# A change to a kernel

A Trainium2 kernel in raw Bass for eight cores. Each change is traced through the code before it is run; then its result is given, and at the end why.

## The inputs

From the reference program:

~~~python
kernel_name = 'mk_macaron_d1_jaxref_2048_7c9bac'
def setup_inputs(seed: int = 0):
    np.random.seed(seed)
    _w = jnp.asarray
    def _L0_attn_setup():
        import jax, jax.numpy as jnp
        import numpy as np
        import math
        EMBED_DIM = 2048
        NUM_HEADS = 32
        GROUPS = 4
        HEAD_DIM = EMBED_DIM // NUM_HEADS
        HPG = NUM_HEADS // GROUPS
        key = jax.random.key(seed)
        k_x, k_wq, k_bq, k_wkv, k_bkv = jax.random.split(key, 5)
        B, L = (4, 4096)
        scale = 1.0 / math.sqrt(EMBED_DIM)
        return {'x': jax.random.normal(k_x, (B, L, EMBED_DIM), dtype=jnp.float32), 'Wq': jax.random.normal(k_wq, (EMBED_DIM, EMBED_DIM), dtype=jnp.float32) * scale, 'bq': jax.random.normal(k_bq, (EMBED_DIM,), dtype=jnp.float32) * 0.01, 'Wkv': jax.random.normal(k_wkv, (EMBED_DIM, 2 * HEAD_DIM * GROUPS), dtype=jnp.float32) * scale, 'bkv': jax.random.normal(k_bkv, (2 * HEAD_DIM * GROUPS,), dtype=jnp.float32) * 0.01}
    _L0_attn_in = _L0_attn_setup()
    def _L0_ffn_setup():
        import jax, jax.numpy as jnp
        import numpy as np
        ZERO_POINT = 128.0
        def _dequant(wq, scale):
            return (wq.astype(jnp.float32) - ZERO_POINT) * scale[:, None]
        key = jax.random.key(seed)
        ks = jax.random.split(key, 7)
        H, I = (2048, 8192)
        B, S = (2, 2048)
        hidden_state = jax.random.normal(ks[0], (B, S, H), dtype=jnp.float32)
        gate_w = jax.random.randint(ks[1], (I, H), 0, 256, dtype=jnp.int32)
        up_w = jax.random.randint(ks[2], (I, H), 0, 256, dtype=jnp.int32)
        down_w = jax.random.randint(ks[3], (H, I), 0, 256, dtype=jnp.int32)
        gate_scale = jax.random.uniform(ks[4], (I,), dtype=jnp.float32) * 0.02
        up_scale = jax.random.uniform(ks[5], (I,), dtype=jnp.float32) * 0.02
        down_scale = jax.random.uniform(ks[6], (H,), dtype=jnp.float32) * 0.02
        return {'hidden_state': hidden_state, 'gate_w': gate_w, 'gate_scale': gate_scale, 'up_w': up_w, 'up_scale': up_scale, 'down_w': down_w, 'down_scale': down_scale}
    _L0_ffn_in = _L0_ffn_setup()
    _d = {
        "L0_attn_x": _L0_attn_in["x"],
        "L0_attn_Wq": _L0_attn_in["Wq"],
        "L0_attn_bq": _L0_attn_in["bq"],
        "L0_attn_Wkv": _L0_attn_in["Wkv"],
        "L0_attn_bkv": _L0_attn_in["bkv"],
        "L0_ffn_gate_w": _L0_ffn_in["gate_w"],
        "L0_ffn_gate_scale": _L0_ffn_in["gate_scale"],
        "L0_ffn_up_w": _L0_ffn_in["up_w"],
        "L0_ffn_up_scale": _L0_ffn_in["up_scale"],
        "L0_ffn_down_w": _L0_ffn_in["down_w"],
        "L0_ffn_down_scale": _L0_ffn_in["down_scale"],
    }
    _x0 = _d["L0_attn_x"]
    _d["L0_attn_x"] = jax.random.normal(jax.random.fold_in(jax.random.key(seed), 1), (1, 16384, 2048), dtype=_x0.dtype)
    del _x0
    return _d
~~~

## The kernel

This version passes the check below. Parts that the changes do not touch are left out, as marked.

~~~python
import contextlib
import numpy as np
import concourse.bass as bass
import concourse.mybir as mybir
from concourse.bass_utils import run_bass_kernel_spmd
F32 = mybir.dt.float32
BF16 = mybir.dt.bfloat16
F16 = mybir.dt.float16
I32 = mybir.dt.int32
AF = mybir.ActivationFunctionType
ALU = mybir.AluOpType
N_CORES = 8
T, D, I, G, HD = 2048, 2048, 8192, 4, 64
TT = 1024
HT = TT // 2
KB = D // 128
NCK = 4
IB = I // 128 // NCK
NP = IB // 2
SLAB = 16 * 128
CST = 3 * NP
NS = NCK * CST
# ... lines 23 to 49 left out
def set_number(f, c, w):
    return f * NS + c * CST + w
def kept_in(s):
# ... lines 53 to 59 stand in the diff
    return s // NS == kept_in(s)
INT_ORDER = {s: n for n, s in enumerate(s for s in range(4 * NS) if from_ints(s))}
LOADS, INT_LOADS, STORES = {}, {}, {}
for _s in range(4 * NS):
# ... lines 64 to 67 left out
def sums_done(s):
# ... lines 69 to 71 left out
    return 64 * c + 48 + 2 * (w - 2 * NP + 1), 32 * c + 16 + 2 * (w - 2 * NP + 1)
# ... lines 73 to 75 left out
def in_ffn(n):
    return n in (1, 2, 5)
# ... lines 78 to 90 stand in the diff
    for _half in range(2):
        for _u in range(32):
            if (_n, _half) != (4, 0):
                _count[_u % x_ring(_n)] += 16
                X_LOADS[_n, _half, _u] = _count[_u % x_ring(_n)]
Y_ORDER = {1: 0, 2: 1, 5: 2}
# ... lines 97 to 125 left out
def build_program():
    nc = bass.Bass("TRN2", target_bir_lowering=False)
    d_x = nc.dram_tensor("x", [2, KB, 128, TT], F32, kind="ExternalInput").ap()
# ... lines 129 to 134 left out
    d_at = nc.dram_tensor("at", [2, GH, TT], F32, kind="Internal").ap()
    with contextlib.ExitStack() as stack:
        e = stack.enter_context
        Z = e(nc.sbuf_tensor("Z", [128, 112 * HT], BF16))
        WS = e(nc.sbuf_tensor("WS", [128, 3 * SETW], BF16))
        STG = e(nc.sbuf_tensor("STG", [128, 3 * 1024], F32))
        SG = e(nc.sbuf_tensor("SG", [128, 7 * HT], F32))
        RES = e(nc.sbuf_tensor("RES", [128, NR * TT], F32))
        MR = e(nc.sbuf_tensor("MR", [128, 2 * TT], F32))
        CON = e(nc.sbuf_tensor("CON", [128, CON_N], F32))
        PS = e(nc.psum_tensor("PS", [128, 4096], F32))
        zb, ws, stg, sg, res, mr, con, ps = (X[:] for X in (Z, WS, STG, SG, RES, MR, CON, PS))
        zh = Z[:].bitcast(F16)
        zf = Z[:].bitcast(F32)
# ... lines 149 to 151 left out
        ones = con[:, C_ONE:C_ONE + 128]
        ab = stg[:, 0:2 * TT]
        sem = {}
        for name in ("cld cds x00 x01 x02 x03 x04 x05 x06 x07 xi0 xi1 xad xa0 xa1 xa2 xa3 "
                     "wlh0 wlh1 wlh2 wli0 wli1 wli2 cvt wst0 wst1 wst2 wld0 wld1 wld2 "
# ... lines 157 to 163 stand in the diff
            return zh[:, o:o + HT]
        def ya(n, k, t):
            o = (0 if n == 2 else 56 * HT) + k * TT + t * HT
            return zb[:, o:o + HT]
        def hc(q, j):
            o = 56 * HT + (j * 7 + q) * HT
# ... lines 170 to 173 left out
        def vv_ap(a, g):
            o = (32 if a == 0 else 96) * 256 + g * TT
            return zf[:, o:o + TT]
        def x0_ap(k, t):
            if k < 14:
                o = 56 * 256 + k * TT + t * HT
                return zf[:, o:o + HT]
            o = (k - 14) * TT + t * HT
            return res[:, o:o + HT]
# ... lines 183 to 199 stand in the diff
            return stg[:, (e % 2) * TT:(e % 2 + 1) * TT]
        def y_ap(n, u):
            o = 4 * TT + (u % 4) * HT
            return (stg_h if for_ffn(n) else stg_b)[:, o:o + HT]
        def y_mem(n, u):
            k, t = unit(n, 1, u)
# ... lines 206 to 209 left out
        def mean(t):
            return mr[:, t * HT:(t + 1) * HT]
        def rstd(t):
            return mr[:, TT + t * HT:TT + (t + 1) * HT]
# ... lines 214 to 224 left out
        def bank(b):
            return ps[:, b * HT:(b + 1) * HT]
# ... lines 227 to 230 left out
        def res_ap(q, t0, t1):
            o = (q % NR) * TT
            return res[:, o + t0 * HT:o + t1 * HT]
# ... lines 234 to 238 left out
        with nc.Block() as block:
            @block.sync
            def _(sync):
                def x_load(n, half, u):
# ... lines 243 to 246 left out
                            sync.wait_ge(sem["ls1"], 32 * n + u - r + 1)
                            sync.wait_ge(sem["lsq"], 32 * n + u - r + 1)
                        else:
                            sync.wait_ge(sem["lny"], 32 * n + u - r + 1)
                    elif half == 0:
                        sync.wait_ge(sem["lny"], 32 * n)
# ... lines 253 to 255 left out
                        sync.wait_ge(sem["ls1"], 32 * n + 32)
# ... lines 257 to 265 left out
                            sync.wait_ge(sem["aou"], 32)
# ... lines 267 to 269 left out
                    sync.dma_start(out=x_ap(n, half, u), in_=src[LN_TILE[n], k][:, t * HT:(t + 1) * HT]).then_inc(
                        sem[f"lx{u % r}"], 16)
                def y_store(n, u):
                    sync.wait_ge(sem["lny"], 32 * n + u + 1)
# ... lines 274 to 276 left out
                def y_loads(n, f):
                    for r in range(4):
                        sync.wait_ge(sem[f"yst{r}"], 128 * (Y_ORDER[n] + 1))
                    sync.wait_ge(sem["pmd"], 7 * set_number(f, 3, 2 * NP))
                    for q in range(4):
                        o = ((0, 1, 2, 5)[q] if for_ffn(n) else q) * 8 * HT
                        sync.dma_start(out=zb[:, o:o + 8 * HT], in_=d_y[q]).then_inc(sem["yld"], 16)
                def xa_load(b):
                    q = 128 + b
                    sync.wait_ge(sem[f"gac{q % NR}"], gac_done(q - NR))
                    if b >= NR:
                        sync.wait_ge(sem["ls1"], 32 * 4 + 2 * (b - NR) + 2)
                        sync.wait_ge(sem["lsq"], 32 * 4 + 2 * (b - NR) + 2)
                    sync.dma_start(out=res_ap(q, 0, 2), in_=d_xo[0, b]).then_inc(sem[f"xa{b % NR}"], 16)
                def load(s):
                    if 2 * NS <= s < 2 * NS + 3:
                        sync.wait_ge(sem["wfa"], (30, 33, 40)[s - 2 * NS])
                    else:
                        sync.wait_ge(sem["pmd"], 7 * (s - 2))
                    if s < 3 * NS:
                        k = kept_in(s) * NS + s % NS
                        sync.wait_ge(sem[f"wst{k % 3}"], STORES[k])
                    sync.dma_start(out=raw_ap(s), in_=d_wb[s % NS]).then_inc(sem[f"wld{s % 3}"], 16)
                def weights(s):
                    n = s + 2
# ... lines 302 to 309 stand in the diff
                    d = e // 2 + 8 * (e % 2 == 0)
                    sync.dma_start(out=xi_ap(e), in_=d_x[f, d]).then_inc(sem[f"xi{e % 2}"], 16)
                def spread(a, b):
                    if b == 0:
# ... lines 314 to 330 stand in the diff
                        for p in range(22):
                            for u in A_P1[0].get(p, ()):
                                x_load(3, 0, u)
                            for u in A_P2[0].get(p, ()):
# ... lines 335 to 350 stand in the diff
                            x_load(4, 1, u)
                    for c in range(NCK):
                        for w in range(CST):
                            weights(set_number(f, c, w))
                            if f < 2 and c == 0 and w >= 2 * NP:
                                x_first(f, 2 * w - 4 * NP)
# ... lines 357 to 376 left out
            def _(tensor):
# ... lines 378 to 387 left out
                def gate_up(f, c, j, m):
# ... lines 389 to 393 left out
                    def banks_free():
# ... lines 395 to 397 left out
                        elif f == 2 and c == 0:
                            tensor.wait_ge(sem["apr"], 32)
                            tensor.wait_ge(sem["lst"], 2 * 5)
                            if m:
                                tensor.wait_ge(sem["as8"], 2)
# ... lines 403 to 410 left out
                    def before(i, k):
                        if i == 0:
                            if k == 0:
                                tensor.wait_ge(sem["wcs"], sums_done(s)[0])
                                banks_free()
# ... lines 416 to 422 stand in the diff
                            if i == 3:
                                tensor.wait_ge(sem["s1c"], s + 1)
                            elif i == 4:
# ... lines 426 to 433 left out
                def down(f, c, p):
# ... lines 435 to 437 left out
                    def before(i, k):
# ... lines 439 to 455 left out
                        elif k == 7 and p == 0:
                            if i < 2:
                                tensor.wait_ge(sem["hup"], 4 * last + 1 + i)
                            elif i < 5:
                                tensor.wait_ge(sem["hcb"], 5 * last + (1, 5, 3)[i - 2])
# ... lines 461 to 470 stand in the diff
                    for c in range(NCK):
                        for j in range(NP):
                            gate_up(f, c, j, 0)
                            gate_up(f, c, j, 1)
                        for p in range(NP):
# ... lines 476 to 481 left out
                def evicted(a, pos):
                    what, m = A_POS[a][pos]
                    if what == "kv":
                        return sem["akv"], 8 * a + 2 * m + 2
                    if what == "q":
                        return sem["apr"], 16 * a + m + 1
                    return sem["lst"], 2 * (3 + a) + m + 1
                def score(a, b):
                    tensor.wait_ge(sem["apr"], 16 * a + b + 1)
                    if b == 0 and a == 1:
                        tensor.wait_ge(sem["as8"], 1)
# ... lines 493 to 498 left out
                    mm.then_inc(sem["psc"], 1)
                def attention(a):
# ... lines 501 to 506 left out
                    for pos, (what, m) in enumerate(A_POS[a]):
                        p = pos % 3
                        if pos >= 3:
                            tensor.wait_ge(*evicted(a, pos - 3))
                        elif a == 1:
                            tensor.wait_ge(*evicted(0, 21 - (21 - pos) % 3))
# ... lines 513 to 518 left out
                        for k in range(16):
                            for t in range(2):
                                if a == 1 and pos == 0:
                                    tensor.wait_ge(sem["lny"], 32 * n + 2 * k + t + 1)
                                mm = tensor.matmul(bank(2 * p + t), w[:, k * 128:(k + 1) * 128], ya(n, k, t),
                                                   start=(k == 0), stop=(k == 15))
                        mm.then_inc(sem["wfa"], 1)
                        if what == "q" and m >= 1:
                            score(a, m - 1)
# ... lines 528 to 535 stand in the diff
                attention(1)
                feed_forward(2)
                feed_forward(3)
            @block.scalar
            def _(scalar):
                def convert(s, quarters):
                    for r in quarters:
                        scalar.wait_ge(sem[f"{'wlh' if r >= 2 else 'wli'}{s % 3}"], INT_LOADS[s])
                        scalar.activation(out=wq_ap(s, r, view_of(s)), in_=wq_ap(s, r, view_of(s)),
                                          func=AF.Copy, bias=-128.0).then_inc(sem["cvt"], 1)
# ... lines 546 to 548 left out
                def keep(s):
                    scalar.wait_ge(sem["cvt"], 4 * INT_ORDER[s] + 4)
                    scalar.dma_start(out=d_wb[s % NS], in_=raw_ap(s)).then_inc(sem[f"wst{s % 3}"], 16)
                def convert_rest(s):
                    if s + 1 < 4 * NS and from_ints(s + 1):
                        convert(s + 1, (0, 1))
# ... lines 555 to 557 left out
                    if f < 3 and c in (1, 2) and 0 <= w - P1_SET < 16:
                        square(F_PHASE[f] + 1, 16 * (c - 1) + w - P1_SET)
# ... lines 560 to 566 stand in the diff
                        scalar.wait_ge(sem[f"lx{u % x_ring(n)}"], X_LOADS[n, 0, u])
                    if u == 0 and n in (2, 3, 5):
                        for r in range(4):
                            scalar.wait_ge(sem[f"yst{r}"], 128 * (1 if n == 2 else 2))
                    if k == 0:
                        if n > 0:
                            scalar.wait_ge(sem["lny"], 32 * n)
                        dst = rstd(t)
                    else:
                        if u >= 2:
                            scalar.wait_ge(sem["ls2"], 32 * n + u - 1)
                        dst = sq_ap(n, u % 2)
                    scalar.activation(out=dst, in_=x_ap(n, 0, u), func=AF.Square).then_inc(sem["lsq"], 1)
                def mean_of(n, t, b):
                    scalar.wait_ge(sem["lps"], 2 * n + t + 1)
# ... lines 582 to 588 stand in the diff
                    g = 2 * P
                    stats = j == 0 and f < 3 and c in (2, 3)
                    if stats:
                        mean_of(F_PHASE[f] + 1, c - 2, 4)
                    if j > 0:
                        scalar.wait_ge(sem["hup"], 4 * (P - 1) + 3)
                    elif f == 2 and c == 0:
                        scalar.wait_ge(sem["psc"], 32)
# ... lines 597 to 599 left out
                    scalar.activation(out=s1, in_=bank(0), func=AF.Copy).then_inc(sem["s1c"], 1)
# ... lines 601 to 608 left out
                    scalar.activation(out=g11, in_=bank(0), func=AF.Silu, scale=lo).then_inc(sem["gsl"], 1)
# ... lines 610 to 617 left out
                def up(f, c, j):
# ... lines 619 to 622 left out
                    scalar.activation(out=s1, in_=bank(4), func=AF.Copy).then_inc(sem["s1c"], 1)
# ... lines 624 to 626 left out
                def down(f, c, p):
# ... lines 628 to 635 left out
                    scalar.activation(out=s1, in_=bank(b0 + 1), func=AF.Copy).then_inc(sem["s1c"], 1)
# ... lines 637 to 642 left out
                    scalar.activation(out=res_ap(q1, 0, 1), in_=bank(b0 + 1), func=AF.Copy, scale=hi).then_inc(
                        sem["dna"], 1)
                    scalar.wait_ge(sem["dne"], 6 * d + 4)
                    scalar.activation(out=res_ap(q0, 1, 2), in_=bank(b0), func=AF.Copy, scale=lo).then_inc(
                        sem["dna"], 1)
                    scalar.wait_ge(sem["dne"], 6 * d + 5)
                    scalar.activation(out=res_ap(q1, 1, 2), in_=res_ap(q1, 1, 2), func=AF.Copy, scale=hi).then_inc(
                        sem["dna"], 1)
                    scalar.wait_ge(sem["dne"], 6 * d + 6)
                    scalar.activation(out=res_ap(q0, 0, 1), in_=res_ap(q0, 0, 1), func=AF.Copy, scale=lo).then_inc(
                        sem["dna"], 1)
# ... lines 654 to 663 stand in the diff
                    scalar.wait_ge(sem["ad0"], a + 1)
                    scalar.activation(out=ab[0:GH, 0:TT], in_=ab[0:GH, TT:2 * TT], func=AF.Exp).then_inc(
                        sem["aex"], 1)
                scalar.wait_ge(sem["cld"], 16)
                scalar.activation(out=con[:, C_DS2:C_DS2 + 16], in_=con[:, C_DS:C_DS + 16], func=AF.Copy,
# ... lines 669 to 680 stand in the diff
                    if f == 2:
                        for a in range(2):
                            for pos, (what, m) in enumerate(A_POS[a]):
                                if a == 1 and pos == 1:
                                    exponential(0)
                                if what == "kv":
                                    scalar.wait_ge(sem["wfa"], 20 * a + m + 1)
                                    if a == 1:
                                        scalar.wait_ge(sem["apr"], 16)
                                    for p0, dst in ((0, kk_ap(m)), (64, vv_ap(a, m))):
                                        scalar.activation(
                                            out=dst[p0:p0 + 64], in_=pair(pos % 3)[p0:p0 + 64],
                                            func=AF.Identity,
                                            bias=con[p0:p0 + 64, C_BKV + m:C_BKV + m + 1]).then_inc(
# ... lines 695 to 703 stand in the diff
                                    mean_of(3 + a, m, 2 * (pos % 3))
                                    deviation(3 + a, m)
                            scores(a)
                    for c in range(NCK):
                        for j in range(NP):
# ... lines 709 to 712 left out
                        for p in range(NP):
                            down(f, c, p)
            @block.vector
            def _(vector):
# ... lines 717 to 737 stand in the diff
                def variance(n, t, b):
                    i = 2 * n + t + 1
# ... lines 740 to 746 stand in the diff
                                                op0=ALU.mult, op1=ALU.subtract).then_inc(sem["lst"], 1)
                    vector.wait_ge(sem["lst"], i)
                    vector.tensor_scalar(out=v, in0=v, scalar1=0.0, scalar2=EPS,
# ... lines 750 to 765 stand in the diff
                        vector.wait_ge(sem[f"yst{u % 4}"], 128 * Y_ORDER[n] + 16 * (u // 4))
                    elif for_ffn(n):
                        dst = yc(((0, 5), (1, 2))[k // 8][t], k % 8)
                    else:
                        dst = ya(n, k, t)
                    vector.tensor_mul(dst, x_ap(n, 1, u), rstd(t)).then_inc(sem["lny"], 1)
                def normalise(n, units):
                    for u in units:
                        if u % 2 == 0:
                            centre(n, u)
# ... lines 776 to 782 stand in the diff
                    i = 32 * (0, 1, 0, 0, 2, 3)[n] + 4 * k
                    vector.tensor_sub(yc(3, k), yc(5, k), yc(0, k)).then_inc(sem["yct"], 1)
                    vector.wait_ge(sem["yct"], i + 1)
                    vector.tensor_sub(yc(4, k), yc(2, k), yc(3, k)).then_inc(sem["yct"], 1)
                    vector.tensor_sub(yc(5, k), yc(2, k), yc(5, k)).then_inc(sem["yct"], 1)
                    vector.wait_ge(sem["yct"], i + 2)
                    vector.tensor_sub(yc(6, k), yc(1, k), yc(4, k)).then_inc(sem["yct"], 1)
# ... lines 790 to 794 left out
                def sums_apart(s, step):
                    v = view_of(s)
                    before = sums_done(s)[0]
                    if s % CST < 2 * NP:
                        before -= 3
                        if step == 0:
                            arrived(s, 2)
                            vector.tensor_add(wq_ap(s, 4, v), wq_ap(s, 2, v), wq_ap(s, 3, v)).then_inc(sem["wcs"], 1)
                        elif step == 1:
                            arrived(s, 4)
                            vector.wait_ge(sem["wcs"], before + 1)
                            vector.tensor_sub(wq_ap(s, 5, v), wq_ap(s, 4, v), wq_ap(s, 0, v)).then_inc(sem["wcs"], 1)
                        else:
                            vector.wait_ge(sem["wcs"], before + 2)
                            vector.tensor_sub(wq_ap(s, 6, v), wq_ap(s, 1, v), wq_ap(s, 5, v)).then_inc(sem["wcs"], 1)
                        return
                    if step == 0:
                        arrived(s, 2)
                        vector.tensor_add(wq_ap(s, 5, v), wq_ap(s, 2, v), wq_ap(s, 3, v))
                        arrived(s, 4)
                        vector.tensor_add(wq_ap(s, 4, v), wq_ap(s, 0, v), wq_ap(s, 1, v)).then_inc(sem["wcs"], 1)
                    elif step == 1:
                        vector.tensor_add(wq_ap(s, 6, v), wq_ap(s, 0, v), wq_ap(s, 3, v)).then_inc(sem["wcs"], 1)
# ... lines 818 to 844 left out
                        vector.wait_ge(sem["psc"], 32)
# ... lines 846 to 914 left out
                def add_tile(f, p):
                    for which in range(2):
# ... lines 917 to 920 left out
                        vector.tensor_add(res_ap(q, 0, 2), res_ap(q, 0, 2), xi_ap(e)).then_inc(sem["xad"], 1)
                def norm_unit(f, c, w):
                    if f < 3 and c in (1, 2) and 0 <= w - P1_SET < 16:
# ... lines 924 to 931 stand in the diff
                    vector.scalar_tensor_tensor(
                        out=sg[:, o:o + TT], in0=pair(p), scalar=con[:, C_BQ + b:C_BQ + b + 1],
                        in1=kk_ap(b // 4), op0=ALU.add, op1=ALU.mult).then_inc(sem["apr"], 1)
                def softmax(a):
                    vector.wait_ge(sem["as8"], a + 1)
                    vector.tensor_sub(ab[0:GH, TT:2 * TT], ab[0:GH, 0:TT], ab[0:GH, 0:TT]).then_inc(
                        sem["ad0"], 1)
                    vector.wait_ge(sem["aex"], a + 1)
                    vector.reciprocal(ab[0:GH, TT:2 * TT], ab[0:GH, 0:TT]).then_inc(sem["arc"], 1)
                    vector.wait_ge(sem["arc"], a + 1)
                    vector.tensor_mul(ab[0:GH, TT:2 * TT], ab[0:GH, TT:2 * TT], ab[0:GH, 0:TT]).then_inc(
                        sem["aat"], 1)
                def attend(a, b):
# ... lines 945 to 970 stand in the diff
                        for a in range(2):
                            if a == 0:
                                vector.wait_ge(sem["pmd"], 7 * 2 * NS)
                            for pos, (what, m) in enumerate(A_POS[a]):
# ... lines 975 to 983 left out
                                else:
                                    for u in A_P1[0].get(pos, ()):
                                        sums(3, u)
                                if what == "ln":
                                    variance(3 + a, m, 2 * (pos % 3))
# ... lines 989 to 997 stand in the diff
                                vector.wait_ge(sem["pmd"], 7 * set_number(f, c, 0))
# ... lines 999 to 1022 left out
                        for p in range(NP):
                            def between():
# ... lines 1025 to 1027 left out
                                if f < 3 and c == 3 and p >= 4 and for_ffn(n):
                                    vector.wait_ge(sem["yld"], 64 * (Y_ORDER[n] + 1))
# ... lines 1030 to 1035 left out
            def _(gpsimd):
                def int_load(s):
                    if s >= 3:
                        gpsimd.wait_ge(sem["pmd"], 7 * (s - 2))
                    for h, name in ((1, "wlh"), (0, "wli")):
                        o = (s % 3) * SETW + h * SLAB
                        gpsimd.dma_start(out=view_of(s)[:, o:o + SLAB],
                                         in_=d_wint[s % NS][:, h * SLAB:(h + 1) * SLAB]).then_inc(
# ... lines 1044 to 1047 left out
                def outputs(f, c, p):
                    for which in range(2):
                        q = out_q(f, c, p, which)
                        d = p + 8 * (1 - which)
                        if f < 2 and c == 0:
                            gpsimd.wait_ge(sem["xad"], 16 * f + 2 * p + which + 1)
                            gpsimd.dma_start(out=d_xo[f, d], in_=res_ap(q, 0, 2)).then_inc(sem[f"gac{q % NR}"], 16)
# ... lines 1055 to 1057 left out
                def attention_slab(z):
                    if z < 9:
                        gpsimd.wait_ge(sem["pmd"], 7 * (2 * NS - 2 + z // 3))
# ... lines 1061 to 1067 stand in the diff
                        z = 0
                        for a in range(2):
                            for pos, (what, m) in enumerate(A_POS[a]):
# ... lines 1071 to 1076 left out
                                if a == 1:
                                    for b in A_ATT.get(pos, ()):
                                        gpsimd.wait_ge(sem["aou"], b + 1)
                                        gpsimd.dma_start(out=d_xo[0, b], in_=res_ap(128 + b, 0, 2)).then_inc(
                                            sem[f"gac{b % NR}"], 16)
                    for c in range(NCK):
                        for w in range(CST):
# ... lines 1084 to 1086 left out
                            if f == 2 and c == 0 and 2 <= w < 10:
                                for b in (2 * w - 4, 2 * w - 3):
                                    gpsimd.wait_ge(sem["aou"], 16 + b + 1)
# ... lines 1090 to 1102 left out
def kernel(L0_attn_x, L0_attn_Wq, L0_attn_bq, L0_attn_Wkv, L0_attn_bkv,
# ... lines 1104 to 1110 left out
    res = run_bass_kernel_spmd(nc, in_maps, core_ids=list(range(N_CORES)))
    out = np.stack([np.asarray(r["xo"], dtype=np.float32) for r in res.results], axis=0)
    return np.ascontiguousarray(out.transpose(0, 1, 4, 2, 3)).reshape(1, T * N_CORES, D)
~~~

## The check

Each version is built for the chip and then run in the instruction-level simulator with its race detector on. The run must end, and the outputs must be finite and agree with the reference within bounds. A version can fail by a data race, a semaphore race, a deadlock, NaN or inf, wrong values, a read of memory that it has not written, or a refusal by the build. The simulator fills memory that was never written with NaN and refuses most reads of bytes that still belong to an earlier tile.

## Change 1, to the kernel above

~~~diff
--- before.py
+++ after.py
@@ -53,7 +53,7 @@
     c, w = divmod(s % NS, CST)
     if w < 2 * NP:
         return 1 if c == NCK - 1 and w % 2 == 0 else 0
-    return (0, 0, 1, 1, 4, 4, 4, 4)[w - 2 * NP]
+    return (0, 4, 1, 4, 0, 4, 1, 4)[w - 2 * NP]
 def from_ints(s):
     return s // NS <= kept_in(s)
 def kept(s):
@@ -78,13 +78,15 @@
 def for_ffn(n):
     return n in (0, 1, 4, 5)
 def unit(n, half, u):
-    if half == 0 and in_ffn(n):
+    if half == 0 and (in_ffn(n) or n == 0):
         return u % 16, u // 16
+    if half == 1 and n == 0:
+        return (u % 16) // 2 + 8 * (u % 2), u // 16
     if half == 1 and for_ffn(n):
         return u // 4 + 8 * (u % 2), (u % 4) // 2
     return u // 2, u % 2
 def x_ring(n):
-    return 4 if in_ffn(n) else 7 if n == 3 else 3
+    return 4 if in_ffn(n) else 7
 X_LOADS = {}
 _count = [0] * 7
 for _n in range(1, 6):
@@ -157,7 +159,7 @@
                      "wla0 wla1 wla2 wla3 wla4 wla5 wla6 wla7 wla8 wcs wc3 pmd wfa "
                      "s1c ued gsl hup hcb dne dna gac0 gac1 gac2 gac3 "
                      "lx0 lx1 lx2 lx3 lx4 lx5 lx6 yst0 yst1 yst2 yst3 yld ls1 lsq ls2 lps lmn lms lst lve lsd lrs lxc lny yct "
-                     "akv adk apr psc as8 ad0 aex arc aat ats abl0 abl1 amu aou").split():
+                     "akv adk0 adk1 adk2 adk3 apr psc as8 ad0 aex arc aat ats abl0 abl1 abl2 amu aou").split():
             sem[name] = e(nc.semaphore(name))
         def yc(q, k):
             o = (q * 8 + k) * HT
@@ -183,17 +185,22 @@
         def sg_ap(i):
             return sg[:, i * HT:(i + 1) * HT]
         s1, g11, up_u, up_v, ga_u, ga_v, ga_c = (sg_ap(i) for i in range(7))
-        att = sg[:, 4 * HT:6 * HT]
+        def at_ap(a, b):
+            if b % 3 < 2:
+                return stg[:, (b % 3) * TT:(b % 3 + 1) * TT]
+            return sg[:, 4 * HT:6 * HT] if a == 0 else stg[:, 2 * TT:3 * TT]
         def sq_ap(n, i):
             return stg[:, 2 * TT + i * HT:2 * TT + (i + 1) * HT]
+        def var_ap(n, i):
+            return stg[:, i * HT:(i + 1) * HT] if n == 0 else sq_ap(n, i)
         def x_ap(n, half, u):
             if n == 0:
                 return x0_ap(*unit(n, half, u))
             if (n, half) == (4, 0):
                 return res_ap(128 + u // 2, u % 2, u % 2 + 1)
-            if n == 4 or n == 3 and u % 7 < 3:
-                return sg_ap(4 + u % x_ring(n))
-            if n == 3:
+            if n in (3, 4):
+                if u % 7 < 3:
+                    return sg_ap(4 + u % 7)
                 return stg[:, (u % 7 - 3) * HT:(u % 7 - 2) * HT]
             return stg[:, (u % 4) * HT:(u % 4 + 1) * HT]
         def xi_ap(e):
@@ -302,8 +309,8 @@
                     if n < 4 * NS and not 2 * NS <= n < 2 * NS + 2 and not from_ints(n):
                         load(n)
                 def x_first(f, e):
-                    if f == 1 and e < 2:
-                        sync.wait_ge(sem["lny"], 32 * 2)
+                    if e < 2:
+                        sync.wait_ge(sem["lny"], 32 * (f + 1))
                     q = 16 * f + e
                     if q >= 2:
                         sync.wait_ge(sem["xad"], q - 1)
@@ -314,17 +321,17 @@
                         sync.wait_ge(sem["aat"], a + 1)
                         sync.dma_start(out=d_at[a], in_=ab[0:GH, TT:2 * TT]).then_inc(sem["ats"], 16)
                         sync.wait_ge(sem["ats"], 16 * (a + 1))
-                    if b >= 2:
-                        sync.wait_ge(sem["aou"], 16 * a + b - 1)
-                    o = (b % 2) * TT
+                    if b >= 3:
+                        sync.wait_ge(sem["aou"], 16 * a + b - 2)
                     for h in range(2):
                         row = d_at[a, 2 * b + h:2 * b + h + 1].broadcast_to([64, TT])
-                        sync.dma_start(out=ab[64 * h:64 * h + 64, o:o + TT], in_=row).then_inc(
-                            sem[f"abl{b % 2}"], 16)
+                        sync.dma_start(out=at_ap(a, b)[64 * h:64 * h + 64], in_=row).then_inc(
+                            sem[f"abl{b % 3}"], 16)
                 sync.dma_start(out=con[:, 0:C_N], in_=d_con).then_inc(sem["cld"], 16)
-                for k in range(KB):
-                    dst = zf[:, 56 * 256 + k * TT:56 * 256 + (k + 1) * TT] if k < 14 else res[:, (k - 14) * TT:(k - 13) * TT]
-                    sync.dma_start(out=dst, in_=d_x[0, k]).then_inc(sem[f"x0{k // 2}"], 16)
+                for t in range(2):
+                    for k in range(KB):
+                        sync.dma_start(out=x0_ap(k, t), in_=d_x[0, k][:, t * HT:(t + 1) * HT]).then_inc(
+                            sem[f"x0{4 * t + k // 4}"], 16)
                 for f in range(4):
                     n = F_PHASE[f] + 1
                     if f == 2:
@@ -335,16 +342,16 @@
                                 x_load(3, 1, u)
                         for b in range(NR):
                             xa_load(b)
-                        spread(0, 0)
-                        spread(0, 1)
-                        for b in range(2, 16):
+                        for b in range(3):
                             spread(0, b)
-                            if b + 2 < 16:
-                                xa_load(b + 2)
-                        for u in range(16):
+                        for b in range(3, 16):
+                            spread(0, b)
+                            if b + 1 < 16:
+                                xa_load(b + 1)
+                        for u in range(7):
                             x_load(4, 1, u)
                         load(2 * NS)
-                        for u in range(16, 20):
+                        for u in range(7, 20):
                             x_load(4, 1, u)
                         load(2 * NS + 1)
                         for u in range(20, 32):
@@ -416,7 +423,7 @@
                                 if first and n in Y_ORDER:
                                     tensor.wait_ge(sem["yld"], 64 * (Y_ORDER[n] + 1))
                             if first and n not in Y_ORDER:
-                                tensor.wait_ge(sem["lny"], 32 * n + 4 * k + 1)
+                                tensor.wait_ge(sem["lny"], 32 * n + (4 if n else 2) * k + 1)
                         elif i == 1 and first:
                             tensor.wait_ge(sem["yct"], 32 * (0, 1, 2, 3)[f] + 4 * k + 2)
                         elif k == 0:
@@ -461,10 +468,17 @@
                         if k == 7 and p == 0 and i == 0:
                             tensor.wait_ge(sem["hup"], 4 * last + 1)
                     products(s, 4 * (p % 2), DN_PROD, hc, before)
+                def x0_sums(t, b):
+                    for k in range(KB):
+                        if k % 4 == 0:
+                            tensor.wait_ge(sem[f"x0{4 * t + k // 4}"], 64)
+                        tensor.matmul(bank(b), ones, x0_ap(k, t), start=(k == 0), stop=(k == KB - 1)).then_inc(
+                            sem["ls1"], 1)
                 def ln_half(n, t, b):
-                    done = 32 * n + (16 * (t + 1) if in_ffn(n) else 32)
+                    done = 32 * n + (16 * (t + 1) if in_ffn(n) or n == 0 else 32)
                     tensor.wait_ge(sem["ls1"], done)
-                    tensor.matmul(bank(b), ones, mean(t), start=True, stop=True)
+                    if n > 0:
+                        tensor.matmul(bank(b), ones, mean(t), start=True, stop=True)
                     tensor.wait_ge(sem["ls2"], done)
                     tensor.matmul(bank(b + 1), ones, rstd(t), start=True, stop=True).then_inc(sem["lps"], 1)
                 def feed_forward(f):
@@ -528,8 +542,9 @@
                     score(a, 15)
                 tensor.wait_ge(sem["cld"], 16)
                 tensor.wait_ge(sem["cds"], 2)
-                ln_half(0, 0, 4)
-                ln_half(0, 1, 6)
+                for t in range(2):
+                    x0_sums(t, 4 + 2 * t)
+                    ln_half(0, t, 4 + 2 * t)
                 feed_forward(0)
                 feed_forward(1)
                 attention(0)
@@ -560,7 +575,7 @@
                 def square(n, u):
                     k, t = unit(n, 0, u)
                     if n == 0:
-                        scalar.wait_ge(sem[f"x0{k // 2}"], 32)
+                        scalar.wait_ge(sem[f"x0{4 * t + k // 4}"], 64)
                     elif n == 4:
                         scalar.wait_ge(sem["aou"], k + 1)
                     else:
@@ -582,7 +597,7 @@
                     scalar.activation(out=mean(t), in_=bank(b), func=AF.Copy, scale=1.0 / D).then_inc(sem["lmn"], 1)
                 def deviation(n, t):
                     scalar.wait_ge(sem["lve"], 2 * n + t + 1)
-                    scalar.activation(out=sq_ap(n, 1), in_=sq_ap(n, 0), func=AF.Sqrt).then_inc(sem["lsd"], 1)
+                    scalar.activation(out=var_ap(n, 1), in_=var_ap(n, 0), func=AF.Sqrt).then_inc(sem["lsd"], 1)
                 def gate(f, c, j):
                     s = set_number(f, c, 2 * j)
                     P = 32 * f + 8 * c + j
@@ -654,10 +669,7 @@
                     convert_first(s)
                 def scores(a):
                     scalar.wait_ge(sem["psc"], 16 * (a + 1))
-                    if a == 1:
-                        scalar.wait_ge(sem["aou"], 16)
-                    else:
-                        scalar.wait_ge(sem["lny"], 32 * 4)
+                    scalar.wait_ge(sem["lny"], 32 * (4 + a))
                     scalar.activation(out=ab[0:GH, 0:TT], in_=ps[0:GH, 3072:4096], func=AF.Copy,
                                       scale=1.0 / 8.0).then_inc(sem["as8"], 1)
                 def exponential(a):
@@ -669,12 +681,13 @@
                                   scale=0.5).then_inc(sem["cds"], 1)
                 for u in range(32):
                     square(0, u)
-                    if u % 4 == 3 and u >= 15:
-                        convert(0, ((2, 3, 0, 1, None)[(u - 15) // 4],) if u < 31 else ())
-                mean_of(0, 0, 4)
+                    if u == 19:
+                        mean_of(0, 0, 4)
+                    if u == 23:
+                        deviation(0, 0)
                 mean_of(0, 1, 6)
-                deviation(0, 0)
                 deviation(0, 1)
+                convert(0, (2, 3, 0, 1))
                 keep(0)
                 convert(1, (2, 3))
                 for f in range(4):
@@ -695,9 +708,9 @@
                                                 sem["akv"], 1)
                                     scalar.wait_ge(sem["akv"], 8 * a + 2 * m + 2)
                                     scalar.dma_start(out=kk_ap(m)[64:128], in_=kk_ap(m)[0:64]).then_inc(
-                                        sem["adk"], 16)
+                                        sem[f"adk{m}"], 16)
                                     scalar.dma_start(out=vv_ap(a, m)[0:64], in_=vv_ap(a, m)[64:128]).then_inc(
-                                        sem["adk"], 16)
+                                        sem[f"adk{m}"], 16)
                                 for u in A_P1[a].get(pos, ()):
                                     square(3 + a, u)
                                 if what == "ln":
@@ -717,21 +730,22 @@
                 def sums(n, u):
                     k, t = unit(n, 0, u)
                     x = x_ap(n, 0, u)
-                    if n == 0:
-                        vector.wait_ge(sem[f"x0{k // 2}"], 32)
-                    elif n == 4:
+                    if n == 4:
                         vector.wait_ge(sem["aou"], k + 1)
-                    else:
+                    elif n > 0:
                         vector.wait_ge(sem[f"lx{u % x_ring(n)}"], X_LOADS[n, 0, u])
                     if k == 0:
                         if n > 0:
                             vector.wait_ge(sem["lxc"], 32 * n)
-                        vector.tensor_copy(mean(t), x).then_inc(sem["ls1"], 1)
+                            vector.tensor_copy(mean(t), x).then_inc(sem["ls1"], 1)
                         vector.wait_ge(sem["lsq"], 32 * n + u + 1)
+                        if u > 0:
+                            vector.wait_ge(sem["ls2"], 32 * n + u)
                         vector.sem_inc(sem["ls2"], 1)
                         return
-                    vector.wait_ge(sem["ls1"], 32 * n + u)
-                    vector.tensor_add(mean(t), mean(t), x).then_inc(sem["ls1"], 1)
+                    if n > 0:
+                        vector.wait_ge(sem["ls1"], 32 * n + u)
+                        vector.tensor_add(mean(t), mean(t), x).then_inc(sem["ls1"], 1)
                     vector.wait_ge(sem["lsq"], 32 * n + u + 1)
                     vector.wait_ge(sem["ls2"], 32 * n + u)
                     vector.tensor_add(rstd(t), rstd(t), sq_ap(n, u % 2)).then_inc(sem["ls2"], 1)
@@ -740,7 +754,7 @@
                     vector.wait_ge(sem["lmn"], i)
                     if i > 1:
                         vector.wait_ge(sem["lsd"], i - 1)
-                    v = sq_ap(n, 0)
+                    v = var_ap(n, 0)
                     vector.tensor_mul(v, mean(t), mean(t)).then_inc(sem["lms"], 1)
                     vector.wait_ge(sem["lms"], i)
                     vector.scalar_tensor_tensor(out=v, in0=bank(b + 1), scalar=1.0 / D, in1=v,
@@ -750,16 +764,17 @@
                                          op0=ALU.max, op1=ALU.add).then_inc(sem["lve"], 1)
                 def inverse(n, t):
                     vector.wait_ge(sem["lsd"], 2 * n + t + 1)
-                    vector.reciprocal(rstd(t), sq_ap(n, 1)).then_inc(sem["lrs"], 1)
+                    vector.reciprocal(rstd(t), var_ap(n, 1)).then_inc(sem["lrs"], 1)
                 def centre(n, u):
                     if n > 0:
                         vector.wait_ge(sem[f"lx{u % x_ring(n)}"], X_LOADS[n, 1, u])
-                    vector.wait_ge(sem["lmn"], 2 * n + 2)
+                    t = unit(n, 1, u)[1]
+                    vector.wait_ge(sem["lmn"], 2 * n + 2 if n > 0 else t + 1)
                     x = x_ap(n, 1, u)
-                    vector.tensor_sub(x, x, mean(unit(n, 1, u)[1])).then_inc(sem["lxc"], 1)
+                    vector.tensor_sub(x, x, mean(t)).then_inc(sem["lxc"], 1)
                 def scale(n, u):
                     k, t = unit(n, 1, u)
-                    vector.wait_ge(sem["lrs"], 2 * n + 2)
+                    vector.wait_ge(sem["lrs"], 2 * n + 2 if n > 0 else t + 1)
                     vector.wait_ge(sem["lxc"], 32 * n + u + 1)
                     if n in Y_ORDER:
                         dst = y_ap(n, u)
@@ -776,7 +791,10 @@
                             centre(n, u + 1)
                             scale(n, u)
                             scale(n, u + 1)
-                        if for_ffn(n) and n not in Y_ORDER and u % 4 == 3:
+                        if n == 0 and u >= 16 and u % 2 == 1:
+                            vector.wait_ge(sem["lny"], u + 1)
+                            combine_y(n, u // 2 - 8)
+                        if n == 4 and u % 4 == 3:
                             vector.wait_ge(sem["lny"], 32 * n + u + 1)
                             combine_y(n, u // 4)
                 def combine_y(n, k):
@@ -924,8 +942,8 @@
                         sums(F_PHASE[f] + 1, 16 * (c - 1) + w - P1_SET)
                 def score_product(a, b, p):
                     o = (b % 2) * TT
-                    if b == 0:
-                        vector.wait_ge(sem["adk"], 128 * (a + 1))
+                    if b % 4 == 0:
+                        vector.wait_ge(sem[f"adk{b // 4}"], 32 * (a + 1))
                     vector.wait_ge(sem["wfa"], 20 * a + 5 + b)
                     if 16 * a + b >= 2:
                         vector.wait_ge(sem["psc"], 16 * a + b - 1)
@@ -945,26 +963,30 @@
                     q = 128 + 16 * a + b
                     if a == 1:
                         slot_free(q)
-                    vector.wait_ge(sem[f"abl{b % 2}"], 32 * (8 * a + b // 2 + 1))
+                    vector.wait_ge(sem[f"abl{b % 3}"], 32 * (a * ((18 - b % 3) // 3) + b // 3 + 1))
+                    at = at_ap(a, b)
                     if a == 1:
-                        vector.tensor_mul(res_ap(q, 0, 2), ab[:, (b % 2) * TT:(b % 2 + 1) * TT],
-                                          vv_ap(a, b // 4)).then_inc(sem["aou"], 1)
+                        vector.tensor_mul(res_ap(q, 0, 2), at, vv_ap(a, b // 4)).then_inc(sem["aou"], 1)
                         return
-                    vector.tensor_mul(att, ab[:, (b % 2) * TT:(b % 2 + 1) * TT], vv_ap(a, b // 4)).then_inc(
-                        sem["amu"], 1)
+                    vector.tensor_mul(at, at, vv_ap(a, b // 4)).then_inc(sem["amu"], 1)
                     vector.wait_ge(sem["amu"], b + 1)
                     vector.wait_ge(sem[f"xa{b % NR}"], 16 * (b // NR + 1))
-                    vector.tensor_add(res_ap(q, 0, 2), res_ap(q, 0, 2), att).then_inc(sem["aou"], 1)
+                    vector.tensor_add(res_ap(q, 0, 2), res_ap(q, 0, 2), at).then_inc(sem["aou"], 1)
                 vector.memset(ones, 1.0).then_inc(sem["cds"], 1)
                 for u in range(32):
                     sums(0, u)
-                variance(0, 0, 4)
-                inverse(0, 0)
+                    if u == 19:
+                        variance(0, 0, 4)
+                    if u == 23:
+                        inverse(0, 0)
+                normalise(0, range(2))
                 variance(0, 1, 6)
+                normalise(0, range(2, 4))
                 inverse(0, 1)
+                normalise(0, range(4, 16))
                 for step in range(3):
                     sums_apart(0, step)
-                normalise(0, range(32))
+                normalise(0, range(16, 32))
                 for f in range(4):
                     n = F_PHASE[f] + 1
                     if f == 2:
@@ -989,9 +1011,10 @@
                                     inverse(3 + a, m)
                                 if a == 1 and pos == 16:
                                     vector.wait_ge(sem["wfa"], 20)
+                                if a == 1 and pos == 21:
+                                    for step in range(3):
+                                        sums_apart(2 * NS, step)
                                 normalise(3 + a, A_P2[a].get(pos, ()))
-                        for step in range(3):
-                            sums_apart(2 * NS, step)
                     for c in range(NCK):
                         for j in range(NP):
                             if j == 0 and (f, c) not in ((0, 0), (2, 0)):
@@ -1061,7 +1084,9 @@
                     else:
                         gpsimd.wait_ge(sem["wfa"], z - 8 if z < 36 else z - 2)
                     gpsimd.dma_start(out=wa_ap(z), in_=d_watt[z % 20]).then_inc(sem[f"wla{a_ring(z)}"], 16)
+                gpsimd.wait_ge(sem["x03"], 64)
                 int_load(0)
+                gpsimd.wait_ge(sem["x07"], 64)
                 int_load(1)
                 for f in range(4):
                     if f == 2:
~~~

### Trace

1. Hunks in order.
 - `kept_in`: table for w = 16..23 becomes (0,4,1,4,0,4,1,4).
 - `unit`, `x_ring`: n = 0 goes t-major in both halves; n = 4 gets a ring of 7.
 - Semaphores: `adk` becomes adk0..3; `abl2` is new.
 - `at_ap` (three slots), `var_ap`, and `x_ap` for n = 4 (sg 4..6 plus stg 0..2TT).
 - `x_first`, `spread`, half-tile x0 loads, and the sync order of `xa_load`, `x_load(4,1,u)` and `load`.
 - Tensor: lny threshold for n = 0; `x0_sums`; `ln_half` without the mean product for n = 0.
 - Scalar: x0 waits, `deviation`, `scores`, opening order.
 - Vector: `sums`, `variance`, `inverse`, `centre`, `scale`, `combine_y` placement, `attend`, opening order, `sums_apart(2 * NS)` at pos 21.
 - Gpsimd: waits on x03 and x07.

2. Constants: NP = 8, CST = 24, NS = 96. Old sets with value 0, 1, 4 at w = 16,17 / 18,19 / 20..23 have residues mod 3 of 1,2 / 0,1 / 2,0,1,2. New ones, 16,20 / 18,22 / 17,19,21,23, have 1,2 / 0,1 / 2,1,0,2. `INT_ORDER` is recomputed, and `load` derives its key from `kept_in`. Int and stored sets already alternated in f = 1, c = 3 for w < 16, where even w have value 1 and odd w value 0. A store followed three sets later by an int load existed (18 to 21), and one followed by a sync load too (c = 3, w = 0 to 3). The wait freeing a stored slot is in left-out lines. `load(2 * NS)` and `load(2 * NS + 1)` remain stored sets.

3. x0 arrivals. Per t, k = 0..15 goes to `x0{4 * t + k // 4}`: four DMAs each, total 64, the value waited for by square, `x0_sums` and gpsimd. No partial count is used. Last piece: t = 1, k = 15 on x07, in `res`. Every byte previously loaded is still loaded.

4. Can the n = 0 opening deadlock? `sums(0,19)` needs lsq 20; vector then waits lmn 1. Scalar's square 19 needs ls2 18, then `mean_of(0,0,4)` waits lps 1. Tensor needs its own ls1 16 and ls2 16. All are reachable. Scalar's squares 20 and 21 need ls2 19 and 20, given before the variance; 22 and 23 need 21 and 22, given by sums 20 and 21 after it. `deviation` waits lve 1, already issued; vector's sums 22 and 23 need lsq 23 and 24, which precede `deviation` on scalar. The second half ends with ls2 32, lps 2, lmn 2, lve 2, lsd 2. No cycle.

5. Values and banks. `x0_sums` accumulates sixteen fp32 products with all-ones into bank 4 (t = 0) or 6 (t = 1), start at k = 0, stop at k = 15; `mean_of` multiplies by 1/D. The sum of squares goes to banks 5 and 7, so no group is mixed within a bank. Reads of 4/5 run beside writes to 6/7, different banks. `x0_sums` waits for its data, and `ones` is covered by `cds` 2. ls1 still totals 32, so later bases hold.

6. Does the earlier variance overwrite a square? Squares use stg 2TT..3TT, while `var_ap(0, i)` is stg 0..2HT. That region is next filled by `x_first(0, e)`, now behind lny 32. `variance(0,1)` waits lsd 1 before reusing its v. `deviation(0,1)` writes var 1 only after lve 2, following inverse(0,0). The row rstd(0) is inverted after lps 1, reached through lmn.
 At u = 16 (k = 0) scalar writes rstd(1), and vector waits ls2 16 before its `sem_inc`, so the count is ordered.

7. Normalising n = 0. Units 0..15 are t = 0 with k = u//2 + 8*(u%2); `centre` waits lmn t+1 and `scale` lrs t+1. In-place writing of x0 follows all reads for that t: square (ls2) and the matmuls (before lps). u = 2k writes yc(0,k), making lny 2k+1, exactly the new tensor threshold. For u = 17, combine index 0; for u = 31, index 7. Its four inputs come from u = 0, 1, 16, 17 in the first case, and lny 18 covers them.

8. Formerly lny 1 implied both variances had left banks 4..7. Does anything replace that for the first up? `tensor.wait_ge(sem["wcs"], sums_done(s)[0])` comes before `banks_free()`, and for set 0 vector gives wcs 3 only after inverse(0,1). That closes it. `sums_apart(0)` needs scalar's `convert(0, (2, 3, 0, 1))`, which follows `deviation(0,1)` and the gpsimd loads; quarters 2,3 come first, as `arrived(s, 2)` needs.

9. Spread slots. b = 0,1 use stg halves and b = 2 uses sg 4,5 for a = 0. Score products use sg 0..3. The n = 3 stream used sg 4..6 and stg 0..2TT, but `scores(0)` waits lny 128 and spread follows aat 1. The stg halves are overwritten after ats. Slot reuse: b = 3 waits aou 1, b = 15 waits aou 13, each the completion of b-3. abl counts per a: 6, 5, 5, as (18 - r)//3 gives; one load in flight per semaphore. For a = 1, b = 2, the wait is 32*(5+0+1) = 192, the sixth use. Correct.
 For a = 0, `attend` multiplies in place over identical ranges, then waits amu.

10. For a = 1, slot 2 is stg 2TT..3TT, shared with sq_ap(4). `scores(1)` now waits lny 160, after every n = 4 unit, and spread(1) waits aat 2. n = 5 reuses that region after its loads, behind `sem["aou"], 32`. It holds.

11. n = 4 streaming now fills ab. Could it hit attend(0, 15)? The old target sg 4,5 was `att`, which needed the same end of attend; the visible ls1 `32 * n + 32` wait (its branch heading left out) gives 160, after all a = 0 adds reached aou 16. Ring reuse is lny 128+u-7+1; X_LOADS uses the same ring. Region 0..2TT avoids the squares.

12. Sync order. xa_load now runs 4..15 at b = 3..14; each is preceded by one more spread than before, so vector has more to proceed with. `load(2 * NS)` follows only seven x loads, which need no n = 4 normalising, then wfa 30: slabs 27..29 of slot 0 used. Thus `sums_apart` at pos 21 can be fed. x loads 7..19 wait behind wfa 30, which tensor reaches before vector's late positions; load 2NS+1 waits wfa 33. The map A_P2 is left out, but the pos 16 guard suggests late units.

13. adk{m} receives two DMAs per a, 32*(a+1), before b = 4m, the first use of kk(m). Later products with the same m follow on vector. vv is read after the softmax, which needs all score products and hence all four waits.

14. No fault was found. The riskiest new access is the first up's PSUM writing after early normalisation, closed by the wcs wait ahead of `banks_free()`; next is x_load(4) into ab, closed by ls1 160 and lny 160. The remaining doubt is in left-out lines: the stored-slot wait and A_P2. The forecast is a pass.

Verdict before the run: it passes the check (chance of passing: 85 in 100).

### Result

The version passed the check. It also gave the right result on a Trainium2 chip.

## Why change 1 passed

A near version failed with a semaphore race:

~~~text
SemaphoreRace: Activation (I-27855) waits for semaphore $168 ls2 >= 16, which can be met by DVE (I-33310) (incremented it to 15), DVE (I-33313) (incremented it to 16) and also by DVE (I-33310) (incremented it to 15), DVE (I-33315) (incremented it to 17): on hardware the wait may pass after either.
~~~

From that version to this one (the hunks that bear on the fault; 12 others are left out):

~~~diff
--- before.py
+++ after.py
@@ -741,4 +740,6 @@
                             vector.tensor_copy(mean(t), x).then_inc(sem["ls1"], 1)
                         vector.wait_ge(sem["lsq"], 32 * n + u + 1)
+                        if u > 0:
+                            vector.wait_ge(sem["ls2"], 32 * n + u)
                         vector.sem_inc(sem["ls2"], 1)
                         return
~~~

The easiest place to break is the count on `ls2` at u = 16 of n = 0. Units there are now t-major, so k = 0 recurs after the `tensor_add` of u = 15. That branch raises the count by `vector.sem_inc(sem["ls2"], 1)`, on a path that in the near version had no wait for the previous add. The PSUM page says why this matters: a sequencer instruction waits only for earlier instructions to be dispatched, so its increment can land before an engine instruction completes.

The near version lacked `vector.wait_ge(sem["ls2"], 32 * n + u)` under `if u > 0:`. Its message has Activation waiting `ls2 >= 16`, met by I-33313 or, in its place, by I-33315. Each unit of n = 0 raises the count by one, so these are the add of u = 15 and the `sem_inc` of u = 16, and the waiter is the square of u = 17, which waits u - 1 = 16. That square rewrites `sq_ap(0, 1)`, the operand of add 15. The added wait for 16 orders the increment.

The kernel before the change took n = 0 with k = 0 only at u = 0 and 1, with no add ahead. For in-FFN n, u = 15 and u = 16 fall in different c; the statistics between them wait on `lps` and `lmn`, behind ls2. That vector call site is left out, so this protection is likely only.

The trace in hindsight. The forecast was right. Step 6 decided it: "vector waits ls2 16 before its `sem_inc`, so the count is ordered"; it did not name the waiter at risk, the square of u = 17. Steps 2, 10, 11 and 12 rested in part on left-out lines: the stored-slot wait, the heading over `32 * n + 32`, the branch holding `aou` 32, A_P2 and the slab slots. Step 8 needs `sums_done(0)[0]` to be 3, whose body is left out, though `before -= 3` and the step waits imply it. The passing check settles the doubts of step 14 for this run in the simulator, and the chip gave the right result.

To carry over. When a reordering puts a bare `sem_inc` behind an engine instruction that increments the same semaphore, check that the sequencer first waits for that instruction's count or for a signal that implies it, or drains the engine, or that the `sem_inc` is ordered after every wait that counts that instruction's increment but not the `sem_inc`'s own.
